# A change to a kernel

A Trainium2 kernel in raw Bass. Each change is traced through the code before it is run; then its result is given, and at the end why.

## The inputs

From the reference program:

~~~python
kernel_name = 'mk_conv_preact_d1_conv_nchw768_fd60a1'
_drawn_inputs = setup_inputs
def setup_inputs(seed: int = 0):
    np.random.seed(seed)
    _w = jnp.asarray
    def _rec_inputs():
        import jax
        import jax.numpy as jnp
        _gk = jax.random.key(seed)
        x = -0.0001538 + 1 * jax.random.normal(jax.random.fold_in(_gk, 1), (8, 768, 32, 32), jnp.float32)
        return x
    x = _rec_inputs()
    def _L0_conv_setup():
        import jax, jax.numpy as jnp
        import numpy as np
        N_HEADS = 12
        D_EMBED = 768
        D_HEAD = D_EMBED // N_HEADS
        key = jax.random.key(seed)
        k1, k2, k3, k4, k5 = jax.random.split(key, 5)
        b, c, h, w = (8, D_EMBED, 32, 32)
        scale = 1.0 / np.sqrt(D_EMBED)
        return {'x': jax.random.normal(k1, (b, c, h, w), dtype=jnp.float32), 'in_proj_w': jax.random.normal(k2, (3 * D_EMBED, D_EMBED), dtype=jnp.float32) * scale, 'in_proj_b': jax.random.normal(k3, (3 * D_EMBED,), dtype=jnp.float32) * 0.02, 'out_proj_w': jax.random.normal(k4, (D_EMBED, D_EMBED), dtype=jnp.float32) * scale, 'out_proj_b': jax.random.normal(k5, (D_EMBED,), dtype=jnp.float32) * 0.02}
    _L0_conv_all = _L0_conv_setup()
    _L0_conv_in = {k: v for k, v in _L0_conv_all.items() if k in ('in_proj_w', 'in_proj_b', 'out_proj_w', 'out_proj_b', )}
    del _L0_conv_all
    return {
        "x": x,
        "L0_conv_in_proj_w": _L0_conv_in["in_proj_w"],
        "L0_conv_in_proj_b": _L0_conv_in["in_proj_b"],
        "L0_conv_out_proj_w": _L0_conv_in["out_proj_w"],
        "L0_conv_out_proj_b": _L0_conv_in["out_proj_b"],
    }
def setup_inputs(seed=0):
    import zlib
    import numpy as np
    out = dict(_drawn_inputs(seed))
    spreads = {}
    factors = {'L0_conv_in_proj_b': 2.841, 'L0_conv_out_proj_b': 2.783}
    for name, (base, spread) in spreads.items():
        noise = np.random.default_rng([zlib.crc32(name.encode()), seed]).standard_normal(out[name].shape)
        drawn = base * np.exp(spread * noise) if base else spread * noise
        out[name] = jnp.asarray(drawn.astype(out[name].dtype))
    for name, factor in factors.items():
        out[name] = (out[name] * factor).astype(out[name].dtype)
    return out
~~~

## The kernel

This version passes the check below. Parts that the changes do not touch are left out, as marked.

~~~python
from contextlib import ExitStack
import concourse.bass as bass
from concourse import mybir
F32 = mybir.dt.float32
F32R = mybir.dt.float32r
ALU = mybir.AluOpType
ACT = mybir.ActivationFunctionType
AX_X = mybir.AxisListType.X
P = 128
HALF = 512
D = 64
GROUPS = 32
GN_EPS = 1e-5
SCALE = 0.125
def conv_attention_kernel(nc, x, w_all, b_qkv, b_out, group_mean, out):
    B, C, S = x.shape
    CT = C // P
    PAIRS = C // P
    KT = S // P
    NH = S // HALF
    STEPS = 2 * KT
    N = B * PAIRS
    HEADS = 2 * N
    TILES = N * STEPS
    UNIT = CT * P
    LAG = 2
    PARTS = PAIRS - 2
    PART = CT * NH // PARTS
    STAT_STEPS = (0, 1, 5)
    MAXES = {2: (0,), 3: (1, 2), 4: (3, 4), 5: (5, 6), 6: (7,)}
    OUTS = CT * NH
    PH = 3
    CONSTS = 16 * (1 + 3 * PAIRS)
    assert S == NH * HALF and NH == 2 and D * 2 == P and CT == 6 and PART == len(STAT_STEPS) and KT * P == S
    w_hi_dram = nc.dram_tensor("w_hi_scratch", [PAIRS * 3, P, UNIT], F32, kind="Internal").ap()
    w_lo_dram = nc.dram_tensor("w_lo_scratch", [PAIRS * 3, P, UNIT], F32, kind="Internal").ap()
    wo_hi_dram = nc.dram_tensor("wo_hi_scratch", [CT, P, PAIRS, P], F32, kind="Internal").ap()
    wo_lo_dram = nc.dram_tensor("wo_lo_scratch", [CT, P, PAIRS, P], F32, kind="Internal").ap()
    o_dram = nc.dram_tensor("o_scratch", [N, NH, 2, P, HALF], F32, kind="Internal").ap()
    inv_dram = nc.dram_tensor("inv_scratch", [2, S], F32, kind="Internal").ap()
    x_dram = x.rearrange("b (p j) s -> b p j s", j=CT)
    out_dram = out.rearrange("b (p j) s -> b p j s", j=CT)
    def half_of(i):
        return slice(i * HALF, (i + 1) * HALF)
# ... lines 45 to 57 left out
    bank_of = {c: (0, 1, 0, 1, 1)[k] for k, c in enumerate(chains[0:5])}
    ends = {c: -1 for c in chains[0:5]}
# ... lines 60 to 64 left out
    nth = {}
    for kind in ("qk", "v", "out"):
        nth.update({c: k + 1 for k, c in enumerate([c for c in chains if c[0] == kind])})
    def out_chain(b, c):
        return ("out", b, *divmod(c, CT))
# ... lines 70 to 80 left out
    def turn_step(n):
        return 14 if n % PAIRS == PAIRS - 1 else 6
# ... lines 83 to 87 left out
    UNIT_STEPS = {4: lambda n: ("qk", n + 1, 0), 7: lambda n: ("wo", n, 0), 11: lambda n: ("qk", n + 1, 1),
                  13: lambda n: ("v", n + 2, 0)}
    def unit_of(s):
        n, g = divmod(s, STEPS)
        return unit_no.get(UNIT_STEPS[g](n)) if g in UNIT_STEPS and n < PAIRS else None
    def added(s):
        return s // KT * (KT - 1) + s % KT if s >= 0 else 0
    with ExitStack() as ctx:
        def sb(name, shape, dt=F32):
            return ctx.enter_context(nc.sbuf_tensor(name, shape, dt))
        def ps(name, shape):
            return ctx.enter_context(nc.psum_tensor(name, shape, F32))
        def sem(name):
            return ctx.enter_context(nc.semaphore(name))
# ... lines 102 to 107 left out
        qa = sb("qa", [P, 2, S], F32R)
        ka = sb("ka", [P, 2, S], F32R)
        qb = sb("qb", [P, 2, S], F32R)
        kb = sb("kb", [P, 2, S], F32R)
        v = sb("v", [P, 2, KT, 2, P], F32R)
        work = sb("work", [P, CT, S])
        p_f = work[:, 0:2, :]
        v_t = work[:, 2, :]
        o_n = work[:, 3, :].rearrange("p (i s) -> p i s", i=NH)
        rcp = work[:, 4, :].rearrange("p (i s) -> p i s", i=NH)
        xr = work[:, 5, :].rearrange("p (i s) -> p i s", i=2)
        ph = sb("ph", [P, PH, S], F32R)
# ... lines 120 to 125 left out
        inv_row = sb("inv_row", [KT, P])
# ... lines 127 to 131 left out
        ball = sb("ball", [P, 3 * PAIRS])
# ... lines 133 to 143 left out
        ps_m = ps("ps_m", [P, S])
        ps_o = ps("ps_o", [P, S])
        ps_c = [ps(f"ps_c{i}", [P, HALF]) for i in range(2)]
# ... lines 147 to 152 left out
        w_stored = {name: sem(f"w_stored_{name}") for name in ("qk", "v", "wo")}
# ... lines 154 to 169 left out
        inv_out = sem("inv_out")
        rcp_in = sem("rcp_in")
# ... lines 172 to 178 left out
        x_hi = sem("x_hi")
        x_lo = sem("x_lo")
        chain_done = sem("chain_done")
        qk_read = sem("qk_read")
        v_read = sem("v_read")
        qk_hi = sem("qk_hi")
        qk_dup = sem("qk_dup")
        v_turned = sem("v_turned")
        v_hi = sem("v_hi")
        v_lo = sem("v_lo")
        max_ready = sem("max_ready")
        max_done = sem("max_done")
        scores = sem("scores")
        p_exp = sem("p_exp")
        p_hi = sem("p_hi")
        p_lo = sem("p_lo")
        p_sum = sem("p_sum")
        pv = sem("pv")
        den_turned = sem("den_turned")
        den_done = sem("den_done")
        inv_turned = sem("inv_turned")
        inv_copied = sem("inv_copied")
        den_inv = sem("den_inv")
        bot = sem("bot")
        o_added = sem("o_added")
        o_norm = sem("o_norm")
# ... lines 205 to 207 left out
        block = ctx.enter_context(nc.Block())
        def wait(eng, s, value):
            if value > 0:
                eng.wait_ge(s, value)
        def raw_unit(u):
            return xs[:, u % 2, 0:UNIT] if u < 4 else work[:, 5, 0:UNIT]
        def unit_tiles(u):
            return {"qk": wqk, "v": w2, "wo": w1}[units[u][0]]
        def unit_free(eng, u):
            name, n, h = units[u]
            before = [k for k in range(u) if units[k][0] == name]
            if before:
                eng.wait_ge(w_stored[name], 32 * len(before))
                if name == "qk":
                    eng.wait_ge(chain_done, number["qk", n - 1 + h, 1 - h, 1] + 1)
                elif name == "v":
                    eng.wait_ge(chain_done, number["v", n - 1, 0, 1] + 1)
        def in_unit(t, x):
            return t.rearrange("p (j t d) -> p j t d", t=2, d=D)[:, :, x, :]
        def flat(t):
            return t[:].rearrange("p j n -> p (j n)")
        def x_slot(b, j):
            return xs[:, j % 3, :] if b else work[:, j, :]
# ... lines 231 to 238 left out
        def turn_bank(n, i):
            return ps_o[:, half_of(i)] if n == 0 else ps_c[0][:]
        def w2_no(use):
            return w2_loads.index(use)
        @block.sync
        def _(sp):
            def load_slot(b, j):
                sp.dma_start(xs[:, j % 3, :], x_dram[b, :, j, :]).then_inc(xs_in[j % 3], 16)
            def load_raw(u):
                name, n, h = units[u]
                first = {"qk": h, "v": 2, "wo": 3}[name] * UNIT
                sp.dma_start(raw_unit(u), w_all[n][:, first:first + UNIT]).then_inc(w_raw_in[u % 2], 16)
            def store_unit(u):
                name, n, h = units[u]
                sp.wait_ge(w_lo_done, u + 1)
                for t, d, do in zip(unit_tiles(u), (w_hi_dram, w_lo_dram), (wo_hi_dram, wo_lo_dram)):
                    dst = do[:, :, n, :].rearrange("j p n -> p j n") if name == "wo" else d[
                        3 * n + (2 if name == "v" else h)].rearrange("p (j n) -> p j n", j=CT)
                    sp.dma_start(dst, t[:].bitcast(F32)).then_inc(w_stored[name], 16)
            def next_unit(u):
                store_unit(u)
                if u + 1 < len(units):
                    load_raw(u + 1)
            def load_unit(tiles, u, done):
                for t, d in zip(tiles, (w_hi_dram, w_lo_dram)):
                    sp.dma_start(t[:].bitcast(F32), d[u].rearrange("p (j n) -> p j n", j=CT)).then_inc(done, 16)
            def load_out_unit(tiles, j, done):
                for t, d in zip(tiles, (wo_hi_dram, wo_lo_dram)):
                    sp.dma_start(t[:].bitcast(F32), d[j]).then_inc(done, 16)
            def turn_max(hd):
                sp.wait_ge(max_copied, hd + 1)
                sp.dma_start(qb[D:D + 1, hd % 2, :].bitcast(F32).rearrange("o (t p) -> o t p", p=P), max_row[:].bitcast(F32)).then_inc(max_in, 16)
            def spread_rcp(hd):
                sp.wait_ge(inv_copied, hd + 1)
                sp.dma_start(inv_dram[hd % 2].rearrange("(t p) -> t p", p=P), inv_row[:]).then_inc(inv_out, 16)
                sp.wait_ge(inv_out, 16 * (hd + 1))
                row = inv_dram[hd % 2:hd % 2 + 1, :].broadcast_to([D, S])
                first = D * (hd % 2)
                sp.dma_start(rcp[first:first + D, :, :].rearrange("p i s -> p (i s)"), row).then_inc(rcp_in, 16)
            def load_residual(e, o):
                b, half, j = o[1:]
                wait(sp, stored[e], 16 * ((nth[o] - 1) // 2))
                sp.dma_start(xr[:, e, :], x_dram[b, :, j, half_of(half)]).then_inc(xr_in[e], 16)
            def spill(n, i):
                sp.wait_ge(o_hi, NH * n + i + 1)
                sp.wait_ge(o_lo, NH * n + i + 1)
                for k, t in enumerate((oh, ol)):
                    sp.dma_start(o_dram[n, i, k], t[:].bitcast(F32)).then_inc(o_spilled, 16)
            def load_o(b, half, pairs, tiles, done):
                for k, t in enumerate(tiles):
                    src = o_dram[b * PAIRS + pairs.start:b * PAIRS + pairs.stop, half, k]
                    sp.dma_start(t[:, pairs, :].bitcast(F32), src.rearrange("k p s -> p k s")).then_inc(done, 16)
            def store(e, o):
                b, half, j = o[1:]
                sp.wait_ge(y_done, nth[o])
                sp.dma_start(out_dram[b, :, j, half_of(half)], xr[:, e, :]).then_inc(stored[e], 16)
# ... lines 295 to 311 left out
            for n in range(N):
# ... lines 313 to 378 left out
                if PAIRS <= n + 1 < N:
                    sp.wait_ge(chain_done, number["qk", n + 1, 0, 1] + 1)
                    load_unit(wqk, 3 * ((n + 1) % PAIRS) + 1, wqk_in)
                if n + 1 < PAIRS:
# ... lines 383 to 407 left out
            for e in range(2):
                sp.wait_ge(stored[e], 16 * (B - 1) * OUTS // 2)
            sp.wait_ge(p_lo, TILES)
            sp.wait_ge(p_sum, added(TILES - 1))
            for j in range(CT):
                sp.dma_start(spare[CT + j], x_dram[B - 1, :, j, half_of(1)]).then_inc(tail_x_in[1], 16)
            for c in range(OUTS):
                half, j = divmod(c, CT)
                o = out_chain(B - 1, c)
                sp.wait_ge(y_done, nth[o])
                sp.dma_start(out_dram[B - 1, :, j, half_of(half)], spare[c]).then_inc(stored[c % 2], 16)
            for e in range(2):
                sp.wait_ge(stored[e], 16 * (B * OUTS // 2))
        @block.gpsimd
        def _(pool):
            def rstd(b):
                pool.wait_ge(gn_step, b * 4 + 4)
                nc.gpsimd.tensor_tensor(g_rstd[:], g_var[:], minus_half[:], ALU.pow).then_inc(gn_rstd, 1)
            nc.gpsimd.memset(ident[:], 0.0).then_inc(consts_set, 1)
            pool.wait_ge(consts_set, 1)
            nc.gpsimd.affine_select(out=ident[:], in_=ident[:], compare_op=ALU.not_equal, fill=1.0, base=0,
                                    pattern=[[-1, P]], channel_multiplier=1).then_inc(consts_set, 1)
            pool.wait_ge(consts_set, 2)
            nc.gpsimd.memset(minus_half[:], -0.5).then_inc(consts_set, 1)
            pool.wait_ge(consts_set, 3)
            nc.gpsimd.memset(kb[D:D + 1, :, :].bitcast(F32), 1.0).then_inc(consts_set, 1)
            pool.wait_ge(consts_set, 4)
            rstd(0)
            pool.wait_ge(gn_rstd, 1)
            pool.wait_ge(consts_in, CONSTS)
            q_bias = ball[0:D, :].rearrange("p (k u) -> p k u", u=3)[:, :, 0:2]
            nc.gpsimd.tensor_scalar(q_bias, q_bias, SCALE, None, ALU.mult).then_inc(consts_set, 1)
            def duplicate(c):
                name, n, h, i = c
                k = 2 * (nth[c] - 1)
                pool.wait_ge(qk_hi, k + 2)
                nc.gpsimd.tensor_copy(qa[D:P, h, half_of(i)], qa[0:D, h, half_of(i)]).then_inc(qk_dup, 1)
                pool.wait_ge(qk_dup, k + 1)
                nc.gpsimd.tensor_copy(kb[0:D, h, half_of(i)], ka[D:P, h, half_of(i)]).then_inc(qk_dup, 1)
                pool.wait_ge(qk_dup, k + 2)
            def normalise(hd):
                pool.wait_ge(rcp_in, 16 * hd)
                pool.wait_ge(o_added, hd)
                pool.wait_ge(p_lo, min(KT * hd + 4, TILES))
                first = D * ((hd - 1) % 2)
                rows = o_n[first:first + D, :, :].rearrange("p i s -> p (i s)")
                nc.gpsimd.tensor_tensor(rows, rows, rcp[first:first + D, :, :].rearrange("p i s -> p (i s)"), ALU.mult).then_inc(o_norm, 1)
            def o_low(n, i, high, low):
                pool.wait_ge(o_hi, NH * n + i + 1)
                nc.gpsimd.tensor_tensor(low, o_n[:, i, :], high.bitcast(F32), ALU.subtract).then_inc(o_lo, 1)
            for c in chains[0:2]:
                duplicate(c)
            for s in range(TILES):
                n, g = divmod(s, STEPS)
                b, pair = divmod(n, PAIRS)
                if g % 2 == 0:
                    c = slots[n][g // 2 - 1] if g else slots[n - 1][7] if n else chains[4]
                    if c and c[0] == "qk":
                        wait(pool, p_lo, s)
                        wait(pool, o_norm, s // KT - 1)
                        wait(pool, o_lo, NH * (n - 1) + (2 if g > 8 else 1 if g > 6 else 0))
                        duplicate(c)
                if n and g in (6, 8):
                    o_low(n - 1, g // 8, oh[:], ol[:])
                if s // KT and s % KT == 4:
                    normalise(s // KT)
                    pool.wait_ge(o_norm, s // KT)
                pool.wait_ge(p_hi, s + 1)
                pool.wait_ge(p_sum, added(s))
                wait(pool, pv, s - 1)
                nc.gpsimd.tensor_tensor(pl[:, s % 2, :], p_f[:, s % 2, :], ph[:, s % PH, :].bitcast(F32), ALU.subtract).then_inc(p_lo, 1)
                if b + 1 < B and pair == PARTS and g == 10:
                    rstd(b + 1)
                    pool.wait_ge(gn_rstd, b + 2)
            normalise(HEADS)
            for i in range(NH):
                if i == 0:
                    pool.wait_ge(o_norm, HEADS)
                o_low(N - 1, i, tail_last[0][:, i, :], tail_last[1][:, i, :])
        @block.scalar
        def _(act):
            def split_high(u):
                act.wait_ge(w_raw_in[u % 2], 16 * (u // 2 + 1))
                unit_free(act, u)
                high, raw = flat(unit_tiles(u)[0]), raw_unit(u)
                if units[u][0] == "qk":
                    nc.scalar.activation(in_unit(high, 0), in_unit(raw, 0), ACT.Copy, scale=SCALE)
                    nc.scalar.activation(in_unit(high, 1), in_unit(raw, 1), ACT.Copy).then_inc(w_hi_done, 1)
                else:
                    nc.scalar.activation(high, raw, ACT.Copy).then_inc(w_hi_done, 1)
            def centre(b, j):
                act.wait_ge(mean_read, b + 1)
                if b:
                    act.wait_ge(xs_in[j % 3], 16 * (2 * (b - 1) + j // 3 + 1))
                nc.scalar.activation(x_slot(b, j), x_slot(b, j), ACT.Identity, bias=g_nmean[:]).then_inc(x_cent, 1)
            def normalise_hi(b, j):
                act.wait_ge(gn_rstd, b + 1)
                if b:
                    act.wait_ge(x_cent, CT // 2 + (b - 1) * CT + j + 1)
                    act.wait_ge(chain_done, number["qk", b * PAIRS - 1, 1, 1] + 1)
                elif j % 2:
                    act.wait_ge(x_cent_odd, j // 2 + 1)
                else:
                    act.wait_ge(x_cent, j // 2 + 1)
                nc.scalar.activation(xh[:, j, :], x_slot(b, j), ACT.Copy, scale=g_rstd[:]).then_inc(x_hi, 1)
            def read_chain(c):
                name, n, h, i = c
                if name == "qk":
                    act.wait_ge(chain_done, number[c] + 1)
                    bank = ps_c[bank_of[c]]
                    col = 3 * (n % PAIRS) + h
                    for rows, dst in ((slice(0, D), qa), (slice(D, P), ka)):
                        nc.scalar.activation(dst[rows, h, half_of(i)], bank[rows, :], ACT.Identity,
                                             bias=ball[rows, col:col + 1]).then_inc(qk_hi, 1)
                elif name == "v":
                    act.wait_ge(chain_done, number[c] + 1)
                    if i == 0:
                        wait(act, v_turned, NH * n)
                    bank = ps_c[bank_of[c]]
                    col = 3 * (n % PAIRS) + 2
                    nc.scalar.activation(v_t[:, half_of(i)], bank[:], ACT.Identity, bias=ball[:, col:col + 1]).then_inc(v_read, 1)
            def v_high(n, i):
                act.wait_ge(v_turned, NH * n + i + 1)
                wait(act, pv, STEPS * (n - 1))
                nc.scalar.activation(v[:, n % 2, i * KT // 2:(i + 1) * KT // 2, :, 0:D],
                                     turn_bank(n, i).rearrange("p (t h d) -> p t h d", h=2, d=D), ACT.Copy).then_inc(v_hi, 1)
            def o_high(n, i, high):
                act.wait_ge(o_norm, 2 * n + 2)
                if n < N - 1:
                    wait(act, o_spilled, 32 * (NH * n + i))
                nc.scalar.activation(high, o_n[:, i, :], ACT.Copy).then_inc(o_hi, 1)
            split_high(0)
            split_high(1)
            for j in range(0, CT, 2):
                centre(0, j)
            for j in range(CT):
                normalise_hi(0, j)
            act.wait_ge(consts_in, CONSTS)
            act.wait_ge(consts_set, 5)
            for c in chains[0:2]:
                read_chain(c)
# ... lines 549 to 554 left out
            for s in range(TILES + 2):
# ... lines 556 to 565 left out
                        read_chain(c)
                if s < TILES:
                    act.wait_ge(scores, s + 1)
                    wait(act, p_lo, s - 1)
                    wait(act, p_sum, added(s - 1 if s % KT == 2 else s - 2))
                    nc.scalar.activation(p_f[:, s % 2, :], ps_s[:], ACT.Exp).then_inc(p_exp, 1)
                    act.wait_ge(p_exp, s + 1)
                    wait(act, pv, s - 2)
                    nc.scalar.activation(ph[:, s % PH, :], p_f[:, s % 2, :], ACT.Copy).then_inc(p_hi, 1)
                if hd and t == 1:
                    first = D * ((hd - 1) % 2)
                    act.wait_ge(pv, s - 1)
                    if first == 0:
                        wait(act, o_lo, NH * (hd // 2))
                    nc.scalar.activation(o_n[first:first + D, :, :].rearrange("p i s -> p (i s)"), ps_o[D - first:P - first, :],
                                         ACT.Copy).then_inc(bot, 1)
                if s < TILES and n and g in (5, 7):
                    o_high(n - 1, g // 7, oh[:])
                if s < TILES and b + 1 < B and pair == PAIRS - 1:
                    if 1 <= g < 1 + CT:
                        normalise_hi(b + 1, g - 1)
                    if g < CT:
                        centre(b + 1, g)
# ... lines 589 to 593 left out
        def _(dve):
            def statistics(b, c, src):
                return nc.vector.bn_stats(st[:, c, :], src)
            def average(b):
                dve.wait_ge(stats_done, CT + b * PARTS)
                nc.vector.bn_aggr(mv[:], st[:]).then_inc(gn_step, 1)
            def read_mean(b):
                dve.wait_ge(mean_ready, 2 * b + 1)
                nc.vector.tensor_scalar(g_nmean[:], ps_m[:, HALF:HALF + 1], -1.0, None, ALU.mult).then_inc(mean_read, 1)
                dve.wait_ge(mean_read, b + 1)
                nc.vector.tensor_tensor(g_diff[:], mv[:, 0:1], g_nmean[:], ALU.add).then_inc(gn_step, 1)
                dve.wait_ge(gn_step, 4 * b + 2)
                nc.vector.scalar_tensor_tensor(g_sq[:], g_diff[:], g_diff[:], mv[:, 1:2], ALU.mult, ALU.add).then_inc(gn_step, 1)
            def read_var(b):
                dve.wait_ge(mean_ready, 2 * b + 2)
                nc.vector.tensor_scalar(g_var[:], ps_m[:, HALF:HALF + 1], GN_EPS, None, ALU.add).then_inc(gn_step, 1)
            def normalise_lo(b, j):
                dve.wait_ge(x_hi, b * CT + j + 1)
                nc.vector.scalar_tensor_tensor(xl[:, j, :], x_slot(b, j), g_rstd[:], xh[:, j, :].bitcast(F32),
                                               ALU.mult, ALU.subtract).then_inc(x_lo, 1)
            def read_chain(c):
                name, n, h, i = c
                bank = ps_c[bank_of[c]]
                if name == "qk":
                    col = 3 * (n % PAIRS) + h
                    dve.wait_ge(qk_hi, 2 * nth[c] - 1)
                    nc.vector.scalar_tensor_tensor(qb[0:D, h, half_of(i)], bank[0:D, :], ball[0:D, col:col + 1],
                                                   qa[0:D, h, half_of(i)].bitcast(F32), ALU.add, ALU.subtract)
                    dve.wait_ge(qk_hi, 2 * nth[c])
                    nc.vector.scalar_tensor_tensor(ka[0:D, h, half_of(i)], bank[D:P, :], ball[D:P, col:col + 1],
                                                   ka[D:P, h, half_of(i)].bitcast(F32), ALU.add, ALU.subtract).then_inc(qk_read, 1)
                elif name == "out":
                    e, j = (nth[c] - 1) % 2, i
                    dve.wait_ge(xr_in[e], 16 * ((nth[c] - 1) // 2 + 1))
                    dve.wait_ge(chain_done, number[c] + 1)
                    nc.vector.scalar_tensor_tensor(xr[:, e, :], bank[:], bout[:, j:j + 1], xr[:, e, :],
                                                   ALU.add, ALU.add).then_inc(y_done, 1)
            def v_low(n, i):
                dve.wait_ge(v_hi, NH * n + i + 1)
                part = v[:, n % 2, i * KT // 2:(i + 1) * KT // 2, :, :]
                nc.vector.tensor_tensor(part[:, :, :, D:P], turn_bank(n, i).rearrange("p (t h d) -> p t h d", h=2, d=D),
                                        part[:, :, :, 0:D].bitcast(F32), ALU.subtract).then_inc(v_lo, 1)
            def split_low(u):
                dve.wait_ge(w_hi_done, u + 1)
                (high, low), raw = [flat(t) for t in unit_tiles(u)], raw_unit(u)
                high = high.bitcast(F32)
                if units[u][0] == "qk":
                    nc.vector.scalar_tensor_tensor(in_unit(low, 0), in_unit(raw, 0), SCALE, in_unit(high, 0), ALU.mult, ALU.subtract)
                    nc.vector.tensor_tensor(in_unit(low, 1), in_unit(raw, 1), in_unit(high, 1), ALU.subtract).then_inc(w_lo_done, 1)
                else:
                    nc.vector.tensor_tensor(low, raw, high, ALU.subtract).then_inc(w_lo_done, 1)
            def maximum(hd, m, bank):
                dve.wait_ge(max_ready, KT * hd + m + 1)
                nc.vector.tensor_reduce(nmx[:, hd % 2, m:m + 1], bank[:], AX_X, ALU.max, negate=True).then_inc(max_done, 1)
            def copy_maxima(hd):
                dve.wait_ge(max_turned, hd + 1)
                nc.vector.tensor_copy(max_row[:], ps_m[0:KT, 0:P]).then_inc(max_copied, 1)
            for j in range(CT):
                dve.wait_ge(x0_in[j], 16)
                for k in range(NH):
                    last = statistics(0, j * NH + k, x_slot(0, j)[:, half_of(k)])
# ... lines 655 to 658 left out
            for j in range(1, CT, 2):
                nc.vector.tensor_scalar(x_slot(0, j), x_slot(0, j), g_nmean[:], None, ALU.add).then_inc(x_cent_odd, 1)
            split_low(0)
            for j in range(CT):
                normalise_lo(0, j)
            split_low(1)
            dve.wait_ge(consts_in, CONSTS)
            dve.wait_ge(consts_set, 5)
            for c in chains[0:2]:
                read_chain(c)
            for m in range(2):
                maximum(0, m, (ps_m, ps_s)[m % 2])
            for i in range(NH):
                v_low(0, i)
            split_low(2)
            for m in range(2, KT):
                maximum(0, m, (ps_m, ps_s)[m % 2])
            copy_maxima(0)
            split_low(3)
            for s in range(TILES + 3):
# ... lines 679 to 681 left out
                last = n < N and b + 1 < B and pair == PAIRS - 1
                if hd and t == 1:
                    dve.wait_ge(den_turned, hd)
                    nc.vector.tensor_reduce(den[:], ps_m[:].rearrange("p (t k) -> p t k", k=P), AX_X, ALU.add).then_inc(den_done, 1)
                    dve.wait_ge(den_done, hd)
                    nc.vector.reciprocal(dinv[:], den[:]).then_inc(den_inv, 1)
                if hd and t == 2:
                    dve.wait_ge(inv_turned, hd)
                    nc.vector.tensor_copy(inv_row[:], ps_m[0:KT, 0:P]).then_inc(inv_copied, 1)
                if t == 7 and hd + 1 < HEADS:
                    copy_maxima(hd + 1)
                for i in range(NH):
                    m, at = divmod(s - 1 - i, STEPS)
                    if m >= 0 and m + 1 < N and at == turn_step(m):
                        v_low(m + 1, i)
                if last and 2 <= g < 2 + CT:
                    normalise_lo(b + 1, g - 2)
                if b + 1 < B and pair == PARTS and g == 8:
                    read_mean(b + 1)
                if b + 1 < B and pair == PARTS and g == 10:
                    read_var(b + 1)
                if g % 2 == 0 and s < TILES:
                    c = slots[n][g // 2 - 1] if g else slots[n - 1][7] if n else chains[4]
                    if c:
                        read_chain(c)
                maxes = MAXES.get(t, ()) if hd + 1 < HEADS else ()
                if maxes:
                    maximum(hd + 1, maxes[0], ps_m)
                if s < TILES and t:
                    dve.wait_ge(p_exp, s + 1)
                    if t == 1:
                        wait(dve, den_turned, hd)
                    else:
                        dve.wait_ge(p_sum, added(s) - 1)
                    nc.vector.tensor_tensor(sums[:], p_f[:, (s - 1) % 2, :] if t == 1 else sums[:], p_f[:, s % 2, :],
                                            ALU.add).then_inc(p_sum, 1)
                if len(maxes) > 1:
                    maximum(hd + 1, maxes[1], ps_m)
                first = D * ((hd - 1) % 2)
                o_rows = o_n[first:first + D, :, :].rearrange("p i s -> p (i s)")
                if hd and t == 1:
                    dve.wait_ge(bot, hd)
                    nc.vector.tensor_tensor(o_rows, ps_o[first:first + D, :], o_rows, ALU.add).then_inc(o_added, 1)
                if s < TILES and unit_of(s) is not None:
                    split_low(unit_of(s))
                if s < TILES and b + 1 < B and 1 <= pair <= PARTS and g in STAT_STEPS:
                    k = STAT_STEPS.index(g)
                    if k == 0:
                        dve.wait_ge(part_in, (b * PARTS + pair) * 16)
                    done = statistics(b + 1, (pair - 1) * PART + k, xs[:].rearrange("p r s -> p (r s)")[:, half_of(k)])
                    if k == PART - 1:
# ... lines 733 to 735 left out
            for c in range(OUTS):
                half, j = divmod(c, CT)
                o = out_chain(B - 1, c)
                dve.wait_ge(tail_x_in[half], 16 * CT)
                dve.wait_ge(chain_done, number[o] + 1)
                nc.vector.scalar_tensor_tensor(spare[c], tail_bank[j], bout[:, j:j + 1], spare[c],
                                               ALU.add, ALU.add).then_inc(y_done, 1)
        @block.tensor
        def _(pe):
            pe.wait_ge(gmean_in, 16)
            def mean(b, i):
                pe.wait_ge(gn_step, 4 * b + 1 + 2 * i)
                nc.tensor.matmul(ps_m[:, HALF:HALF + 1], gmean[:], mv[:, 0:1] if i == 0 else g_sq[:],
                                 start=True, stop=True).then_inc(mean_ready, 1)
            def chain_read(c):
                s, per = {"qk": (qk_read, 1), "v": (v_read, 1), "out": (y_done, 1)}[c[0]]
                pe.wait_ge(s, nth[c] * per)
            def bank_free(c):
                before = [a for a in chains[max(0, number[c] - 9):number[c]] if bank_of[a] == bank_of[c]]
                if before:
                    chain_read(before[-1])
            def run_chain(c, js):
                name, n, h, i = c
                bank = ps_c[bank_of[c]]
                if js.start == 0:
                    bank_free(c)
                if name in ("qk", "v"):
                    w = wqk if name == "qk" else w2
                    if i == 0 and js.start == 0:
                        if n < PAIRS:
                            pe.wait_ge(w_lo_done, unit_no[name, n, h] + 1)
                        elif name == "qk":
                            pe.wait_ge(wqk_in, 32 * (2 * (n - PAIRS) + h + 1))
# ... lines 769 to 776 left out
                else:
                    b, half, j_out = c[1:]
                    w = (w1, w2)[(nth[c] - 1) % 2]
                    if js.start == 0:
                        if (nth[c] - 1) % 2 == 0:
                            pe.wait_ge(w1_in, 32 * ((nth[c] - 1) // 2 + 1))
                        else:
                            pe.wait_ge(w2_in, 32 * (w2_no(c) + 1))
# ... lines 785 to 793 left out
                                                    stop=(j == CT - 1 and k == 2))
                if js.stop == CT:
                    last.then_inc(chain_done, 1)
            def max_tile(hd, m, bank):
                n, h = divmod(hd, 2)
                if m == 0:
                    pe.wait_ge(qk_read, nth["qk", n, h, 1])
                    pe.wait_ge(qk_dup, 2 * nth["qk", n, h, 1])
                for i in range(NH):
                    last = nc.tensor.matmul(bank[:, half_of(i)], qa[:, h, m * P:(m + 1) * P], ka[:, h, half_of(i)], start=True, stop=True)
                last.then_inc(max_ready, 1)
            def next_max(hd, m):
                if m == 0:
                    wait(pe, inv_copied, hd - 1)
                pe.wait_ge(max_done, KT * hd + m)
                max_tile(hd, m, ps_m)
            def turn_max(hd):
                pe.wait_ge(max_done, KT * (hd + 1))
                nc.tensor.transpose(ps_m[0:KT, 0:P], nmx[:, hd % 2, :], ident[:]).then_inc(max_turned, 1)
            def turn_v(n, i):
                pe.wait_ge(v_read, nth["v", n, 0, NH - 1])
                bank = turn_bank(n, i)
                for k in range(KT // 2):
                    at = i * HALF + k * P
                    last = nc.tensor.transpose(bank[:, k * P:(k + 1) * P], v_t[:, at:at + P], ident[:])
                last.then_inc(v_turned, 1)
            def values(u):
                n, h, t = u // STEPS, u // KT % 2, u % KT
                pe.wait_ge(p_hi, u + 1)
                if t == 0:
                    wait(pe, o_added, u // KT)
                    if h == 0:
                        pe.wait_ge(v_lo, NH * (n + 1))
                for i in range(NH):
                    nc.tensor.matmul(ps_o[:, half_of(i)], v[:, n % 2, t, h, :], ph[:, u % PH, half_of(i)], start=(t == 0), stop=False)
                pe.wait_ge(p_lo, u + 1)
                for i in range(NH):
                    last = nc.tensor.matmul(ps_o[:, half_of(i)], v[:, n % 2, t, h, :], pl[:, u % 2, half_of(i)], start=False,
                                            stop=(t == KT - 1))
                last.then_inc(pv, 1)
            def tail_part(c, ks):
                half, j = divmod(c, CT)
                w, (o_h, o_l) = tail_w[j], tail_o[half]
                for k in ks:
                    h, l = (o_h[:, k, :], o_l[:, k, :]) if k < PAIRS - 1 else [t[:, half, :] for t in tail_last]
                    for m, (ww, oo) in enumerate(((w[0], h), (w[0], l), (w[1], h))):
                        last = nc.tensor.matmul(tail_bank[j], ww[:, k, :], oo, start=(k == 0 and m == 0),
                                                stop=(k == PAIRS - 1 and m == 2))
                if ks.stop == PAIRS:
                    last.then_inc(chain_done, 1)
# ... lines 844 to 848 left out
            for m in range(KT):
                wait(pe, max_done, m - 1)
                max_tile(0, m, (ps_m, ps_s)[m % 2])
                if m == 1:
# ... lines 853 to 857 left out
            for s in range(TILES + 2):
# ... lines 859 to 862 left out
                c = slots[n][g // 2] if s < TILES else None
                js = range(0, CT // 2) if g % 2 == 0 else range(CT // 2, CT)
                maxes = MAXES.get(t, ()) if hd + 1 < HEADS else ()
                if s < TILES:
                    wait(pe, p_exp, s)
                    if t == 0:
                        pe.wait_ge(max_in, 16 * (hd + 1))
                    rows = slice(t * P, (t + 1) * P)
                    for i in range(NH):
                        nc.tensor.matmul(ps_s[:, half_of(i)], ka[:, h, rows], qa[:, h, half_of(i)], start=True, stop=False)
                    for i in range(NH):
                        last = nc.tensor.matmul(ps_s[:, half_of(i)], kb[0:D + 1, h, rows], qb[0:D + 1, h, half_of(i)],
                                                start=False, stop=True)
                    last.then_inc(scores, 1)
                if c and js.start == 0 and bank_of[c] == 0:
                    turned = len([m for m in range(N - 1) for i in range(NH) if STEPS * m + turn_step(m) + i < s]) + NH
                    pe.wait_ge(v_lo, turned)
                if t == 2:
                    if b + 1 < B and pair == PARTS and g == 10:
                        pe.wait_ge(gn_step, 4 * b + 8)
                    if c:
                        run_chain(c, js)
                    if maxes:
# ... lines 886 to 898 left out
                if hd and t == 0:
                    pe.wait_ge(p_sum, (KT - 1) * hd)
                    wait(pe, max_copied, min(hd + 1, HEADS))
                    if s < TILES and b + 1 < B and pair == PARTS and g == 8:
                        pe.wait_ge(mean_read, b + 2)
# ... lines 904 to 906 left out
                if hd and t == 1:
                    pe.wait_ge(den_inv, hd)
                    nc.tensor.transpose(ps_m[0:KT, 0:P], dinv[:], ident[:]).then_inc(inv_turned, 1)
                if t == 6 and hd + 1 < HEADS:
                    turn_max(hd + 1)
                if s < TILES and n + 1 < N and g - turn_step(n) in range(NH):
                    if g > turn_step(n):
                        pe.wait_ge(v_lo, NH * (n + 1) + 1)
                    turn_v(n + 1, g - turn_step(n))
                if s < TILES and b + 1 < B and pair == PARTS and g in (7, 9):
                    pe.wait_ge(*((max_done, KT * (2 * n + 2)) if g == 7 else (den_inv, 2 * n + 1)))
                    mean(b + 1, g // 9)
            chain_read(out_chain(B - 2, OUTS - 1))
            pe.wait_ge(inv_copied, HEADS)
            pe.wait_ge(max_done, KT * HEADS)
            pe.wait_ge(p_exp, TILES)
            pe.wait_ge(tail_w_in, 16 * 12)
            pe.wait_ge(o_in, 96 * (B - 1) + 32)
# ... lines 925 to 931 left out
            for c in range(CT, OUTS):
                pe.wait_ge(y_done, nth[out_chain(B - 1, c - CT)])
                tail_part(c, range(0, PAIRS))
def kernel(x, L0_conv_in_proj_w, L0_conv_in_proj_b, L0_conv_out_proj_w, L0_conv_out_proj_b):
# ... lines 936 to 939 left out
    B, C, H, W = x.shape
    S, CT, PAIRS = H * W, C // P, C // P
# ... lines 942 to 958 left out
    args = [nc.dram_tensor(n, a.shape, mybir.dt.from_np(a.dtype), kind="ExternalInput").ap() for n, a in arrays.items()]
    out = nc.dram_tensor("out_dram", (B, C, S), F32, kind="ExternalOutput").ap()
# ... lines 961 to 964 left out
~~~

## The check

Each version is built for the chip and then run in the instruction-level simulator with its race detector on. The run must end, and the outputs must be finite and agree with the reference within bounds. A version can fail by a data race, a semaphore race, a deadlock, NaN or inf, wrong values, a read of memory that it has not written, or a refusal by the build. The simulator fills memory that was never written with NaN and refuses most reads of bytes that still belong to an earlier tile.

## Change 1, to the kernel above

~~~diff
--- before.py
+++ after.py
@@ -182,7 +182,9 @@
         qk_read = sem("qk_read")
         v_read = sem("v_read")
         qk_hi = sem("qk_hi")
-        qk_dup = sem("qk_dup")
+        k_low = sem("k_low")
+        q_dup = sem("q_dup")
+        k_dup = sem("k_dup")
         v_turned = sem("v_turned")
         v_hi = sem("v_hi")
         v_lo = sem("v_lo")
@@ -439,19 +441,15 @@
             nc.gpsimd.tensor_scalar(q_bias, q_bias, SCALE, None, ALU.mult).then_inc(consts_set, 1)
             def duplicate(c):
                 name, n, h, i = c
-                k = 2 * (nth[c] - 1)
-                pool.wait_ge(qk_hi, k + 2)
-                nc.gpsimd.tensor_copy(qa[D:P, h, half_of(i)], qa[0:D, h, half_of(i)]).then_inc(qk_dup, 1)
-                pool.wait_ge(qk_dup, k + 1)
-                nc.gpsimd.tensor_copy(kb[0:D, h, half_of(i)], ka[D:P, h, half_of(i)]).then_inc(qk_dup, 1)
-                pool.wait_ge(qk_dup, k + 2)
-            def normalise(hd):
-                pool.wait_ge(rcp_in, 16 * hd)
-                pool.wait_ge(o_added, hd)
-                pool.wait_ge(p_lo, min(KT * hd + 4, TILES))
-                first = D * ((hd - 1) % 2)
-                rows = o_n[first:first + D, :, :].rearrange("p i s -> p (i s)")
-                nc.gpsimd.tensor_tensor(rows, rows, rcp[first:first + D, :, :].rearrange("p i s -> p (i s)"), ALU.mult).then_inc(o_norm, 1)
+                pool.wait_ge(qk_hi, 2 * nth[c])
+                nc.gpsimd.tensor_copy(qa[D:P, h, half_of(i)], qa[0:D, h, half_of(i)]).then_inc(q_dup, 1)
+                pool.wait_ge(q_dup, nth[c])
+                nc.gpsimd.tensor_copy(kb[0:D, h, half_of(i)], ka[D:P, h, half_of(i)]).then_inc(k_dup, 1)
+                pool.wait_ge(k_dup, nth[c])
+            def normalise(n, i):
+                pool.wait_ge(rcp_in, 32 * (n + 1))
+                pool.wait_ge(o_added, 2 * (n + 1))
+                nc.gpsimd.tensor_tensor(o_n[:, i, :], o_n[:, i, :], rcp[:, i, :], ALU.mult).then_inc(o_norm, 1)
             def o_low(n, i, high, low):
                 pool.wait_ge(o_hi, NH * n + i + 1)
                 nc.gpsimd.tensor_tensor(low, o_n[:, i, :], high.bitcast(F32), ALU.subtract).then_inc(o_lo, 1)
@@ -464,14 +462,13 @@
                     c = slots[n][g // 2 - 1] if g else slots[n - 1][7] if n else chains[4]
                     if c and c[0] == "qk":
                         wait(pool, p_lo, s)
-                        wait(pool, o_norm, s // KT - 1)
+                        wait(pool, o_norm, NH * (n if g >= 8 else n - 1))
                         wait(pool, o_lo, NH * (n - 1) + (2 if g > 8 else 1 if g > 6 else 0))
                         duplicate(c)
                 if n and g in (6, 8):
                     o_low(n - 1, g // 8, oh[:], ol[:])
-                if s // KT and s % KT == 4:
-                    normalise(s // KT)
-                    pool.wait_ge(o_norm, s // KT)
+                if n and g in (4, 5):
+                    normalise(n - 1, g - 4)
                 pool.wait_ge(p_hi, s + 1)
                 pool.wait_ge(p_sum, added(s))
                 wait(pool, pv, s - 1)
@@ -479,10 +476,9 @@
                 if b + 1 < B and pair == PARTS and g == 10:
                     rstd(b + 1)
                     pool.wait_ge(gn_rstd, b + 2)
-            normalise(HEADS)
             for i in range(NH):
-                if i == 0:
-                    pool.wait_ge(o_norm, HEADS)
+                normalise(N - 1, i)
+            for i in range(NH):
                 o_low(N - 1, i, tail_last[0][:, i, :], tail_last[1][:, i, :])
         @block.scalar
         def _(act):
@@ -516,7 +512,7 @@
                     act.wait_ge(chain_done, number[c] + 1)
                     bank = ps_c[bank_of[c]]
                     col = 3 * (n % PAIRS) + h
-                    for rows, dst in ((slice(0, D), qa), (slice(D, P), ka)):
+                    for rows, dst in ((slice(D, P), ka), (slice(0, D), qa)):
                         nc.scalar.activation(dst[rows, h, half_of(i)], bank[rows, :], ACT.Identity,
                                              bias=ball[rows, col:col + 1]).then_inc(qk_hi, 1)
                 elif name == "v":
@@ -532,7 +528,7 @@
                 nc.scalar.activation(v[:, n % 2, i * KT // 2:(i + 1) * KT // 2, :, 0:D],
                                      turn_bank(n, i).rearrange("p (t h d) -> p t h d", h=2, d=D), ACT.Copy).then_inc(v_hi, 1)
             def o_high(n, i, high):
-                act.wait_ge(o_norm, 2 * n + 2)
+                act.wait_ge(o_norm, NH * n + i + 1)
                 if n < N - 1:
                     wait(act, o_spilled, 32 * (NH * n + i))
                 nc.scalar.activation(high, o_n[:, i, :], ACT.Copy).then_inc(o_hi, 1)
@@ -569,9 +565,6 @@
                     wait(act, p_lo, s - 1)
                     wait(act, p_sum, added(s - 1 if s % KT == 2 else s - 2))
                     nc.scalar.activation(p_f[:, s % 2, :], ps_s[:], ACT.Exp).then_inc(p_exp, 1)
-                    act.wait_ge(p_exp, s + 1)
-                    wait(act, pv, s - 2)
-                    nc.scalar.activation(ph[:, s % PH, :], p_f[:, s % 2, :], ACT.Copy).then_inc(p_hi, 1)
                 if hd and t == 1:
                     first = D * ((hd - 1) % 2)
                     act.wait_ge(pv, s - 1)
@@ -579,6 +572,10 @@
                         wait(act, o_lo, NH * (hd // 2))
                     nc.scalar.activation(o_n[first:first + D, :, :].rearrange("p i s -> p (i s)"), ps_o[D - first:P - first, :],
                                          ACT.Copy).then_inc(bot, 1)
+                if s < TILES:
+                    act.wait_ge(p_exp, s + 1)
+                    wait(act, pv, s - 2)
+                    nc.scalar.activation(ph[:, s % PH, :], p_f[:, s % 2, :], ACT.Copy).then_inc(p_hi, 1)
                 if s < TILES and n and g in (5, 7):
                     o_high(n - 1, g // 7, oh[:])
                 if s < TILES and b + 1 < B and pair == PAIRS - 1:
@@ -611,17 +608,20 @@
                 dve.wait_ge(x_hi, b * CT + j + 1)
                 nc.vector.scalar_tensor_tensor(xl[:, j, :], x_slot(b, j), g_rstd[:], xh[:, j, :].bitcast(F32),
                                                ALU.mult, ALU.subtract).then_inc(x_lo, 1)
+            def read_q(c):
+                name, n, h, i = c
+                col = 3 * (n % PAIRS) + h
+                dve.wait_ge(qk_hi, 2 * nth[c])
+                nc.vector.scalar_tensor_tensor(qb[0:D, h, half_of(i)], ps_c[bank_of[c]][0:D, :], ball[0:D, col:col + 1],
+                                               qa[0:D, h, half_of(i)].bitcast(F32), ALU.add, ALU.subtract).then_inc(qk_read, 1)
             def read_chain(c):
                 name, n, h, i = c
                 bank = ps_c[bank_of[c]]
                 if name == "qk":
                     col = 3 * (n % PAIRS) + h
                     dve.wait_ge(qk_hi, 2 * nth[c] - 1)
-                    nc.vector.scalar_tensor_tensor(qb[0:D, h, half_of(i)], bank[0:D, :], ball[0:D, col:col + 1],
-                                                   qa[0:D, h, half_of(i)].bitcast(F32), ALU.add, ALU.subtract)
-                    dve.wait_ge(qk_hi, 2 * nth[c])
                     nc.vector.scalar_tensor_tensor(ka[0:D, h, half_of(i)], bank[D:P, :], ball[D:P, col:col + 1],
-                                                   ka[D:P, h, half_of(i)].bitcast(F32), ALU.add, ALU.subtract).then_inc(qk_read, 1)
+                                                   ka[D:P, h, half_of(i)].bitcast(F32), ALU.add, ALU.subtract).then_inc(k_low, 1)
                 elif name == "out":
                     e, j = (nth[c] - 1) % 2, i
                     dve.wait_ge(xr_in[e], 16 * ((nth[c] - 1) // 2 + 1))
@@ -666,6 +666,7 @@
             dve.wait_ge(consts_set, 5)
             for c in chains[0:2]:
                 read_chain(c)
+                read_q(c)
             for m in range(2):
                 maximum(0, m, (ps_m, ps_s)[m % 2])
             for i in range(NH):
@@ -685,9 +686,6 @@
                     nc.vector.tensor_reduce(den[:], ps_m[:].rearrange("p (t k) -> p t k", k=P), AX_X, ALU.add).then_inc(den_done, 1)
                     dve.wait_ge(den_done, hd)
                     nc.vector.reciprocal(dinv[:], den[:]).then_inc(den_inv, 1)
-                if hd and t == 2:
-                    dve.wait_ge(inv_turned, hd)
-                    nc.vector.tensor_copy(inv_row[:], ps_m[0:KT, 0:P]).then_inc(inv_copied, 1)
                 if t == 7 and hd + 1 < HEADS:
                     copy_maxima(hd + 1)
                 for i in range(NH):
@@ -700,13 +698,18 @@
                     read_mean(b + 1)
                 if b + 1 < B and pair == PARTS and g == 10:
                     read_var(b + 1)
+                c = None
                 if g % 2 == 0 and s < TILES:
                     c = slots[n][g // 2 - 1] if g else slots[n - 1][7] if n else chains[4]
                     if c:
                         read_chain(c)
+                if hd and t == 2:
+                    dve.wait_ge(inv_turned, hd)
+                    nc.vector.tensor_copy(inv_row[:], ps_m[0:KT, 0:P]).then_inc(inv_copied, 1)
                 maxes = MAXES.get(t, ()) if hd + 1 < HEADS else ()
-                if maxes:
-                    maximum(hd + 1, maxes[0], ps_m)
+                if t != 2:
+                    for m in maxes:
+                        maximum(hd + 1, m, ps_m)
                 if s < TILES and t:
                     dve.wait_ge(p_exp, s + 1)
                     if t == 1:
@@ -715,8 +718,11 @@
                         dve.wait_ge(p_sum, added(s) - 1)
                     nc.vector.tensor_tensor(sums[:], p_f[:, (s - 1) % 2, :] if t == 1 else sums[:], p_f[:, s % 2, :],
                                             ALU.add).then_inc(p_sum, 1)
-                if len(maxes) > 1:
-                    maximum(hd + 1, maxes[1], ps_m)
+                if t == 2:
+                    for m in maxes:
+                        maximum(hd + 1, m, ps_m)
+                if c and c[0] == "qk":
+                    read_q(c)
                 first = D * ((hd - 1) % 2)
                 o_rows = o_n[first:first + D, :, :].rearrange("p i s -> p (i s)")
                 if hd and t == 1:
@@ -759,6 +765,9 @@
                 bank = ps_c[bank_of[c]]
                 if js.start == 0:
                     bank_free(c)
+                    if bank_of[c] == 0 and ends[c] >= 0:
+                        turned = len([m for m in range(N - 1) for k in range(NH) if STEPS * m + turn_step(m) + k < ends[c] - 1]) + NH
+                        pe.wait_ge(v_lo, turned)
                 if name in ("qk", "v"):
                     w = wqk if name == "qk" else w2
                     if i == 0 and js.start == 0:
@@ -797,8 +806,8 @@
             def max_tile(hd, m, bank):
                 n, h = divmod(hd, 2)
                 if m == 0:
-                    pe.wait_ge(qk_read, nth["qk", n, h, 1])
-                    pe.wait_ge(qk_dup, 2 * nth["qk", n, h, 1])
+                    pe.wait_ge(k_low, nth["qk", n, h, 1])
+                    pe.wait_ge(q_dup, nth["qk", n, h, 1])
                 for i in range(NH):
                     last = nc.tensor.matmul(bank[:, half_of(i)], qa[:, h, m * P:(m + 1) * P], ka[:, h, half_of(i)], start=True, stop=True)
                 last.then_inc(max_ready, 1)
@@ -866,6 +875,8 @@
                 if s < TILES:
                     wait(pe, p_exp, s)
                     if t == 0:
+                        pe.wait_ge(qk_read, nth["qk", n, h, 1])
+                        pe.wait_ge(k_dup, nth["qk", n, h, 1])
                         pe.wait_ge(max_in, 16 * (hd + 1))
                     rows = slice(t * P, (t + 1) * P)
                     for i in range(NH):
@@ -874,9 +885,6 @@
                         last = nc.tensor.matmul(ps_s[:, half_of(i)], kb[0:D + 1, h, rows], qb[0:D + 1, h, half_of(i)],
                                                 start=False, stop=True)
                     last.then_inc(scores, 1)
-                if c and js.start == 0 and bank_of[c] == 0:
-                    turned = len([m for m in range(N - 1) for i in range(NH) if STEPS * m + turn_step(m) + i < s]) + NH
-                    pe.wait_ge(v_lo, turned)
                 if t == 2:
                     if b + 1 < B and pair == PARTS and g == 10:
                         pe.wait_ge(gn_step, 4 * b + 8)
~~~

### Trace

1. Hunks in order.
 - Semaphores: `qk_dup` becomes `q_dup` and `k_dup`; `k_low` is new.
 - Pool: `duplicate` counts per chain. `normalise` takes (n, i), covers 128 partitions of one half of `o_n`/`rcp`, and runs at g=4,5. The `o_norm` and `p_lo` waits change.
 - Act: the `ka` half is read before `qa`. `o_high` waits per half. The `bot` copy moves ahead of the `ph` copy.
 - DVE: `read_q` is split off. `inv_row` is copied after `read_chain`. Maxima run before the sum except at t=2. `read_q` comes after them.
 - PE: the `v_lo` wait moves into `run_chain`. `max_tile` waits `k_low`/`q_dup`. Scores at t=0 wait `qk_read`/`k_dup`.

2. Does the maximum read a complete operand? `max_tile` reads `qa[:, h, ...]` and `ka[:, h, ...]`. The `ka[D:P]` activation is the first `qk_hi` (2k-1), on which `read_chain` waits before writing `ka[0:D]` with `k_low`. `q_dup` follows `qk_hi >= 2k` and the copy to `qa[D:P]`. Both counts are per chain, so `nth[qk,n,h,1]` covers both halves. The first chains give k=1,2. Complete.

3. Do Act and DVE collide in the bank? DVE reads `bank[D:P]` while Act reads `bank[0:D]`. The Trainium skill's PSUM page says different quadrants of one bank may be accessed together. `read_q` reads `[0:D]` after `qk_hi >= 2k`, when both Act reads are done. No collision.

4. Scores use `kb[0:D+1]` and `qb[0:D+1]`. The writers of their rows `[0:D]` signal `k_dup` and `qk_read`, and PE waits for both at t=0. Head 0 waits 2 of each, supplied before the main loop by `duplicate` and `read_q`. The early maximum needs neither buffer. Closed.

5. Is a bank freed before its K read ends? `qk_read` is now on `read_q`, issued after the K read on DVE. The skill's PSUM page calls the VectorE queue strict FIFO, and `k_low` is the earlier instruction on it; each DVE operation drains the pipeline before the next if the next is held. The read of the bank is over. Closed.

6. Deadlock at t=2? DVE does `k_low`, `inv_copied`, the sum, maximum 0, then `read_q`. PE does scores, `run_chain`, then the maxima. Maximum 0 needs `q_dup`, which needs Pool at s: `qk_hi`, `p_lo >= s` (its own previous step), and the `o_norm` and `o_lo` counts. Pool supplies that without DVE's `read_q`. The remaining question is `bank_free` in the chain PE starts at t=2: if its bank equals that of the qk chain DVE is just reading, PE waits for `read_q` while DVE waits for the maximum. The initial banks are 0,1,0,1,1; the later assignment is in lines 60-64, left out. Nothing printed shows neighbouring chains sharing a bank in the loop. Open only in the unseen assignment.

7. `turn_v` writes `ps_c[0]` at t=6 and waits on `v_read`. Before, `turn_max`'s `max_done` wait also implied the DVE chain read of that step; now `read_q` follows maximum 7. That matters only for a qk chain in bank 0 read at g=6 (or 14 for the last pair). v chains for the turn must be read by then, and they are protected by `v_read`. The slots are left out, so no printed conflict follows.

8. The moved `v_lo` wait: `< ends[c] - 1` replaces `< s`. The value of `ends` for loop chains is left out. If it is the step of the second half, s+1, the counts agree exactly. Initial chains have -1 and had no such wait before.

9. Pool `o_norm` counts. At n=1, g=4 `normalise(0,0)` gives 1, and g=5 gives 2. `duplicate` at n=1, g=2 asks 0; at g=8 it asks 2, reached at g=5. At n=2, g=0 it asks 2. All are Pool's own earlier work, so there is no cycle.
 `normalise(n-1,0)` waits `o_added` 2n, made at DVE step 16n+1, and `rcp_in` 32n, from `inv_copied` 2n at step 16n+2. The old normalise of head 2n waited for the same DMA at the same g=4.

10. Is `rcp` overwritten early? Rows for the next even head are sent after `inv_copied` at g=10. Act at g=7 waits `o_norm >= 2n` in `o_high(n-1,1)`; exp at g=8 then feeds `p_exp`, on which DVE waits at g=8, ahead of the g=10 copy. Ordered, despite the removed `pool.wait_ge(o_norm, ...)`.

11. Is `inv_row` overwritten while a DMA reads it? The head copied at g=10 is no longer awaited by Pool at g=12. However `spread_rcp` itself waits `inv_out` on SP before going on, and `turn_max` on SP later gives `max_in`, which PE needs at t=0 of the next head; scores, `p_exp` and DVE follow. The SP call order is left out, but `inv_copied` (t=2) precedes `max_copied` (t=7) for each head. `inv_dram` alternates by parity and is reused at g=10 or g=2, after the g=4 `rcp_in` wait. Two DMAs may be pending on `rcp_in`, but 32n needs all of both, and a third starts only after step 10's chain. No ambiguous wait.

12. `o_n`: `bot` for the upper rows at g=1 follows Act's `o_lo` wait at the previous g=9. The lower rows at g=9 wait `o_lo >= 2n`. `normalise` comes between, after `o_added`. `o_high(n-1,0)` at g=5 needs count 2n-1 from Pool g=4, and half 1 at g=7 needs 2n from g=5. Closed.

13. Act now waits `pv >= s-1` before `ph(s)` at t=1. Value tile s-2 needs `p_hi` and `p_lo` of s-1 only, both from earlier steps. At g=9 `o_lo` 2n comes from Pool g=8 before its own `p_hi` wait. No cycle.

14. Second maxima before the sum: at t=3 DVE waits for maxima 1 and 2. PE needs `max_done` between them and at most `p_lo` s-1 for values, which Pool meets with sums already made. At t=5, same; at t=4 PE can also start a chain between them, whose `bank_free` and `v_lo` waits are for work of earlier DVE steps. No cycle.

15. Tail: `normalise(N-1,i)` waits `rcp_in` 32N and `o_added` 2N, both supplied at steps TILES+1 and TILES+2. `o_low` follows `o_hi`, which follows `o_norm`. `c = None` guards the DVE trailing steps.

16. Weighing: every printed access has an order. The riskiest new access is `read_q` after the maxima; it is closed by `bank_free` waiting on `qk_read`, and by `v_read` for the turned bank, as far as the chain layout allows. A residual risk lies in the unseen bank layout and `ends`. The forecast is a pass.

Verdict before the run: it passes the check (chance of passing: 75 in 100).

### Result

The version failed with a data race.

~~~text
RaceCondition: Single-core race (core 0)
WRITE(inv_row) without proper synchronization with prior op READ(inv_row) that updates inv_out to 1520, but this WRITE only waited on inv_out >= 1504. The prior op is SDMA packets on HWDGE queue of SP (qSPDynamicHW) engines 0,1,2,3,4,5,6,7 (#1292 on engine 0).
Prior Instruction I-2291 :  SP DMACopy wait:S[inv_copied]>=95 out=[dt.float32@inv_scratch_set:[[128, 8], [1, 128]]] in=[dt.float32@inv_row_set:[[128, 8], [1, 128]]] queue=qSPDynamicHW mode=Copy oob_is_err=True cce_op=AluOpType.bypass single_packet=False ant_dge_precooked=True  update:S[inv_out]+=16
Current Instruction I-20945 : DVE TensorCopy wait:S[inv_turned]>=96 out=[dt.float32@inv_row_set:[[128, 8], [1, 128]]] in=[dt.float32@ps_m_set:[[1024, 8], [1, 128]]]  update:S[inv_copied]++1
  Fil
~~~

## Trying a fix

The message, cut after "Fil", sets DVE's `inv_row` write, waiting on `inv_turned` 96, against SP's DMA reading it for `inv_copied` 95. That DMA brings `inv_out` to 1520 = 16*95; DVE's known order reaches 1504 = 16*94. The write is copy 96, at step TILES+2. Before, Pool's `normalise(s // KT)` awaited `rcp_in` 16*95 at step 8*95+4, so later `p_lo` counts carried SP's `inv_out` wait to DVE. The new `if n and g in (4, 5)` leaves copy 95 to the tail. Earlier copies can inherit order through `turn_max` and `max_in`, but `copy_maxima(hd + 1)` stops at HEADS. The repair must put the previous DMA's completion before each overwrite; a wait at the writer also keeps the paired normalisation.

~~~diff
--- before.py
+++ after.py
@@ -705,4 +705,5 @@
                         read_chain(c)
                 if hd and t == 2:
+                    wait(dve, inv_out, 16 * (hd - 1))
                     dve.wait_ge(inv_turned, hd)
                     nc.vector.tensor_copy(inv_row[:], ps_m[0:KT, 0:P]).then_inc(inv_copied, 1)
~~~

Copy 96 now waits for `inv_out` 1520, and the first copy needs no wait. Increment `hd` cannot start until `inv_copied` reaches `hd`, after DVE's wait, so the count is unambiguous. SP needs only copy `hd - 1` to supply it, and earlier copies already had that order, so a deadlock is unlikely. The remaining risk is a second fault in the tail or in the left-out chain layout that the first one hid. Chance of passing: 82 in 100.

The patched version passed the check.

The run confirms that `wait(dve, inv_out, 16 * (hd - 1))` removes the race; the patched version was not run on a chip. It cures the fault and keeps the whole change, giving up only the last copy's freedom from the DMA. The forecast's "SP needs only copy `hd - 1`" is too short: SP must also reach `spread_rcp` in its own order. That, and "earlier copies already had that order", guess at SP's left-out lines.

## Why change 1 failed

The Trainium skill's DMA page gives the rule: only the full completion count shows that a DMA has finished. In the passing kernel Pool's `p_lo` carried that fact to DVE through `pv` and Act's `bot`, on which DVE waits one step before the last copy. On a chip a late DMA could read the last head's values. Eight steps separate the two copies, of which the last two compute no scores, so corruption would probably be rare (not run).

The trace in hindsight. Step 11 went wrong. It asked the right question, noting that the head copied at g=10 "is no longer awaited by Pool at g=12", and then closed it with "`max_in`, which PE needs at t=0 of the next head; scores, `p_exp` and DVE follow". That assumes a next head. `for s in range(TILES + 3)` on DVE makes one more copy at s = 770, while `if s < TILES` guards the scores and the `p_exp` wait. Its other argument, that SP itself waits `inv_out`, orders SP and not DVE.

Step 10 has a wrong detail: DVE's sum does not wait on `p_exp` at g=8, since `if s < TILES and t:` skips t=0. Its wait at g=9 is still ahead of the g=10 copy, so that conclusion stands.

Step 15 visited the tail but did not check the last copy of `inv_row`, and the claim in step 16 that every printed access has an order was false.

Step 5 also leaned on the DVE drain as if it settled completion. The skill's VectorE page says the drain does not make a same-engine read-after-write safe. The patched version keeps that split of reads and passed the simulator, which settles nothing about a chip.

To carry over. When a wait that carried a DMA's completion is moved, removed or made rarer, follow each reused DMA source through every overwrite, the last one included. Here the last overwrite comes after the main loop's tiles, where the scores and maxima that carried the order no longer run.
